# A change to a kernel

A Trainium2 kernel in raw Bass. Each change is traced through the code before it is run; then its result is given, and at the end why.

## The inputs

From the reference program:

~~~python
kernel_name = 'mk_flamingo_gated_d2_seqx_r8_79eb75'
~~~

The reference program's inputs, by name, type and shape:

~~~text
x: float32 [16, 128, 256]
ctx_2048: float32 [16, 128, 256]
g_xattn: float32 [2]
g_ffn: float32 [2]
L0_xattn_ssm_kernel: float32 [16, 256]
L0_xattn_D: float32 [16]
L0_ffn_w12: float32 [8, 256, 256]
L0_ffn_w3: float32 [8, 256, 128]
L0_ffn_router_w: float32 [8, 256]
L0_ffn_expert_bias: float32 [8]
L0_ffn_sw1: float32 [1024, 256]
L0_ffn_sw2: float32 [1024, 256]
L0_ffn_sw3: float32 [256, 1024]
L1_ffn_Wr: float32 [32, 256]
L1_ffn_br: float32 [32]
L1_ffn_W1: float32 [32, 128, 256]
L1_ffn_W2: float32 [32, 256, 128]
L1_ffn_Ws1: float32 [256, 256]
L1_ffn_Ws2: float32 [256, 256]
~~~

## The kernel

This version passes the check below. Parts that the changes do not touch are left out, as marked.

~~~python
from contextlib import ExitStack
import concourse.bass as bass
from concourse import mybir
F32 = mybir.dt.float32
F32R = mybir.dt.float32r
BF16 = mybir.dt.bfloat16
ALU = mybir.AluOpType
ACT = mybir.ActivationFunctionType
AX_X = mybir.AxisListType.X
P = 128
NB = 16
D = 256
T = NB * P
NH0, HD0 = 16, 8
NH1, HD1 = 16, 16
# ... lines 16 to 19 left out
SCALE1 = HD1 ** -0.5
ROUTE_SCALE = 2.5
BLK = 512
# ... lines 23 to 28 left out
class Steps:
    def __init__(self, sem, start=0):
        self.sem, self.n = sem, start
    def up(self, ins, by=1):
        ins.then_inc(self.sem, by)
        self.n += by
        return self.n
def ap_of(view, offset, dims):
    return bass.AP(view.tensor, view.offset + offset, [list(view.ap[0])] + dims)
def build(nc, x, ctx_win, k_blk, v_rows, g_x, g_f, kpad, d_skip, wu0, rw0, eb0, wu1, rw1, br1,
          ident_c, anti_c, identb_c, causal_c, out):
    top = ExitStack()
    with top:
        def sb(name, shape, dt=F32, ctx=top):
# ... lines 43 to 51 stand in the diff
        rstd = sb("rstd", [P, NB])
        ident = sb("ident", [P, P])
        tg = sb("tg", [P, 4])
        router = {tag: (sb(f"router_{tag}", [P, 2, E]), sb(f"router_bias_{tag}", [P, E])) for tag, E in (("f0", E0), ("f1", E1))}
        mhalf = sb("mhalf", [P, NB])
        vpe = sb("vpe", [P, NB])
        nmean = sb("neg_mean", [P, NB])
        nshift = sb("neg_mean_scaled", [P, NB])
        gates0 = nc.dram_tensor("gates0", (E0, T), F32, kind="Internal").ap()
        gates1 = nc.dram_tensor("gates1", (E1, T), F32, kind="Internal").ap()
        s_x = [sem(f"x_loaded{i}") for i in range(4)]
        s_c = sem("identity_loaded")
        s_tl = sem("gates_loaded")
        s_tg = sem("gate_tanh")
# ... lines 66 to 72 left out
        def keep_clock(pe, bank_, n):
            for _ in range(n):
                pe.matmul(bank_[:, 0:P], ident[:], ident[:], start=True, stop=True)
        deviation_sems = {p: (sem(f"{p}_moments"), sem(f"{p}_var_ready"), sem(f"{p}_rstd_ready")) for p in ("a", "f0", "c", "f1")}
        shift_sems = {p: (sem(f"{p}_mean_negated"), sem(f"{p}_shift_ready")) for p in ("a", "c")}
        shift_sems["f1"] = shift_sems["a"]
        SHIFT0 = {"a": 0, "c": 0, "f1": 2}
        def part_of(phase, part):
            first = BPB if phase == "a" else 2 * BPB
            return slice(first, NB) if part else slice(0, first)
        def variances(dve, phase, part):
            moments_made, ready, _ = deviation_sems[phase]
            bs = part_of(phase, part)
# ... lines 86 to 88 left out
            dve.wait_ge(moments_made, part + 1)
            dve.tensor_scalar(vpe[:, bs], mv[:, bs, 1], EPS, None, ALU.add).then_inc(ready, 1)
        def deviations(pool, phase, part):
            _, ready, done = deviation_sems[phase]
            bs = part_of(phase, part)
            pool.wait_ge(ready, part + 1)
            pool.tensor_tensor(rstd[:, bs], vpe[:, bs], mhalf[:, bs], ALU.pow).then_inc(done, 1)
        def negated(dve, phase, part):
            bs = part_of(phase, part)
            dve.tensor_scalar(nmean[:, bs], mv[:, bs, 0], -1.0, None, ALU.mult).then_inc(shift_sems[phase][0], 1)
        def shifts(pool, phase, part):
            bs = part_of(phase, part)
            pool.wait_ge(shift_sems[phase][0], SHIFT0[phase] + part + 1)
            pool.wait_ge(deviation_sems[phase][2], part + 1)
            pool.tensor_tensor(nshift[:, bs], nmean[:, bs], rstd[:, bs], ALU.mult).then_inc(shift_sems[phase][1], 1)
        pa = ExitStack()
        with pa:
            NG, NQ = NB // BPB, NB
            WIN, COLS, KR = 16, 52, 4
            CW = sb("ctx_windows", [P, NG, 4, 2, 16, WIN], ctx=pa)
            KV = sb("pair_products", [P, KR, 2, 16, COLS], ctx=pa)
# ... lines 110 to 134 left out
            x_bank = bk(7)
            REDUCE_AT = {2: 0, 3: 1, 4: 2, 5: 3}
            TURN_AT = {5: 0, 6: 1}
            def acc_bank(b):
                return bk(7 if b >= NB - BPB and b % 2 else 6)[:, 0:D]
            with nc.Block() as block:
                @block.sync
                def _(sp):
                    xv = x.rearrange("(b p) d -> p b d", p=P)
                    def rows(i):
                        sp.dma_start(X[:, 4 * i:4 * i + 4, :], xv[:, 4 * i:4 * i + 4, :]).then_inc(s_x[i], 16)
                    def kernel_table(hq):
                        src = bass.AP(kpad.tensor, kpad.offset + 4 * hq * 384, [[1, P], [384, 4], [1, D]])
                        sp.dma_start(TM[:, 4 * hq:4 * hq + 4, :], src).then_inc(s_kt[hq], 16)
                    def window_quad(hq):
                        sp.dma_start(CW[:, 0, hq].rearrange("p c n w -> p (c n w)"), ctx_win[0, :, hq]).then_inc(s_cq[hq], 16)
                    def window_group(g):
                        sp.dma_start(CW[:, g].rearrange("p q c n w -> p (q c n w)"),
# ... lines 153 to 155 left out
                    rows(0)
# ... lines 157 to 159 left out
                    for i in range(1, NG):
                        rows(i)
                    for g in range(1, NG):
                        window_group(g)
                    for tag, rw, rbias in (("f0", rw0, eb0), ("f1", rw1, br1)):
                        sp.dma_start(router[tag][0][:], rw.rearrange("(c p) e -> p c e", p=P)).then_inc(s_rl, 16)
                        sp.dma_start(router[tag][1][:], rbias.partition_broadcast(P)).then_inc(s_rl, 16)
                @block.gpsimd
                def _(pool):
# ... lines 169 to 171 left out
                    def ring_free(q):
# ... lines 173 to 177 left out
                        if q >= KR:
                            pool.wait_ge(s_y, 2 * (q - KR) + 2)
                    def pairs(q):
                        ring_free(q)
                        win = CW[:, q // 4, q % 4].rearrange("p c n w -> p (c n w)")
                        dst = KV[:, q % KR].rearrange("p c n e -> p (c n e)")
# ... lines 184 to 192 left out
                    pairs(0)
                    pairs(1)
# ... lines 195 to 197 left out
                    pairs(2)
                    pairs(3)
                    for q in range(1, NQ + 1):
                        if q + 3 < NQ:
                            pairs(q + 3)
# ... lines 203 to 210 left out
                def _(act):
                    act.dma_start(ident[:], ident_c).then_inc(s_c, 16)
# ... lines 213 to 216 left out
                    def q_windows(g, half):
# ... lines 218 to 220 left out
                        src = x_bank.rearrange("p (b h i) -> p h b i", b=BPB, i=HD0)
                        for copy in range(2):
                            last = act.activation(qx[:, g % 2, half, :, :, copy, :], src, ACT.Copy)
                        last.then_inc(s_qx, 1)
                    def squares(q):
# ... lines 226 to 230 left out
                        if q >= KR:
                            act.wait_ge(s_y, 2 * (q - KR) + 2)
                        win = CW[:, g, hq].rearrange("p c n w -> p (c n) w")
                        dst = KV[:, q % KR].rearrange("p c n e -> p (c n) e")
                        act.activation(dst[:, :, 0:8], win[:, :, 3:11], ACT.Square).then_inc(s_sq, 1)
                    def normed(g):
# ... lines 237 to 240 left out
                        for j in range(BPB):
                            b = BPB * g + j
                            last = act.activation(xn[:, g % 2, j, :], X[:, b, :], ACT.Identity, bias=nshift[:, b:b + 1],
                                                  scale=rstd[:, b:b + 1])
# ... lines 245 to 254 left out
                    for q in range(NQ - KR):
                        squares(q + KR)
# ... lines 257 to 262 left out
                def _(pe):
                    def turn(g, half):
# ... lines 265 to 267 left out
                        for j in range(BPB):
                            last = pe.transpose(x_bank[:, j * P:(j + 1) * P], xn[:, g % 2, j, half * P:(half + 1) * P], ident[:])
                        last.then_inc(s_xt, 1)
                    def convolve(g, hq, half):
# ... lines 272 to 280 left out
                        for hh in range(4):
                            h = 4 * hq + hh
                            o = ap_of(bank[n % 3][:, hh // 2, :], 256 * (hh % 2), [[64, BPB], [1, COLS]])
                            def moving(c):
                                return KV[:, q % KR, c, 4 * hh:4 * hh + 4, :]
# ... lines 286 to 291 left out
                    def reduce(b):
# ... lines 293 to 296 left out
                        for half in range(2):
                            for k in range(4):
                                last = pe.matmul(acc_bank(b)[:, half * P:(half + 1) * P], Z[:, g % 2, half, j, k, :], ident[:],
# ... lines 300 to 303 left out
                    keep_clock(pe, bk(6), 16)
# ... lines 305 to 317 left out
                def _(dve):
                    st = Steps(s_st)
                    def input_moments(i):
                        dve.wait_ge(s_x[i], 16)
                        for b in range(4 * i, 4 * i + 4):
                            st.up(dve.bn_stats(stats[:, b, :], X[:, b, :]))
                    def table(hq):
                        dve.wait_ge(s_kt[hq], 16)
                        for h in range(4 * hq, 4 * hq + 4):
                            last = dve.scalar_tensor_tensor(TM[:, h, 0:P], anti[:], dbc[:, h:h + 1], TM[:, h, 0:P], ALU.mult, ALU.add)
                        last.then_inc(s_td, 1)
                    def weigh(g, hq, half):
                        n = 8 * g + 2 * hq + half
                        dve.wait_ge(s_y, n + 1)
                        if hq == 0:
# ... lines 333 to 339 stand in the diff
                            dve.tensor_tensor(ap_of(dst, 1024 * j + 32 * hq, [[8, 4], [P, 5], [1, 8]]),
                                              ap_of(src, 64 * j, [[256, 4], [11, 5], [1, 8]]),
                                              ap_of(q, 16 * j, [[64, 4], [1, 5], [1, 8]]), ALU.mult)
                            last = dve.tensor_tensor(ap_of(dst, 1024 * j + 32 * hq + 5 * P, [[8, 4], [P, 3], [1, 8]]),
                                                     ap_of(src, 64 * j + 30, [[256, 4], [-10, 3], [1, 8]]),
                                                     ap_of(q, 16 * j + 5, [[64, 4], [1, 3], [1, 8]]), ALU.mult)
                        last.then_inc(s_z, 1)
                    def residual(b):
                        dve.wait_ge(s_ac, b + 1)
                        dve.scalar_tensor_tensor(X[:, b, :], acc_bank(b), tg[:, 0:1], X[:, b, :], ALU.mult, ALU.add).then_inc(s_xd, 1)
                        dve.wait_ge(s_xd, b + 1)
                        dve.bn_stats(stats[:, b, :], X[:, b, :]).then_inc(s_sd, 1)
                    dve.wait_ge(s_ca, 32)
                    table(0)
# ... lines 354 to 360 left out
                    for g in range(NG):
                        for r in range(8):
                            weigh(g, r // 2, r % 2)
                            if g == 0 and r < 3:
                                input_moments(r + 1)
                            if g == 0 and r == 3:
                                dve.wait_ge(s_st, st.n)
                                variances(dve, "a", 1)
                                negated(dve, "a", 1)
                            if g > 0 and r in REDUCE_AT:
                                residual(BPB * (g - 1) + REDUCE_AT[r])
                            if g == 2 and r == 6:
                                dve.wait_ge(s_sd, 2 * BPB)
                                variances(dve, "f0", 0)
# ... lines 375 to 381 stand in the diff
        KM = sb("k_blocks_sb", [P, KLR, 4 * P], ctx=pn)
        K1 = sb("k_blocks_hi", [P, KR, 4 * P], F32R, pn)
# ... lines 384 to 390 stand in the diff
        s_kl = s_cq + s_cg[0:2]
        s_vl = [s_cg[2], s_kt[0]]
        LOADED = 16
        s_cc = sem("c_causal_loaded")
        s_k1 = sem("c_k_hi_ready")
        s_k2 = sem("c_k_lo_ready")
        s_n = sem("c_normed")
        s_hi = sem("c_x_hi")
        s_lo = sem("c_x_lo")
        s_xt = sem("c_x_t")
# ... lines 401 to 423 stand in the diff
            if b >= 2:
                act.wait_ge(s_lo, b - 1)
            act.activation(xc[:, b % 2, :], X[:, b, :], ACT.Identity, bias=nshift[:, b:b + 1],
                           scale=rstd[:, b:b + 1]).then_inc(s_n, 1)
        def query_hi(act, b):
# ... lines 429 to 456 stand in the diff
            load_values(sp, 1)
        def attention_ahead_act(act, left):
            if left in (12, 11, 4):
                query_normed(act, {12: 0, 11: 1, 4: 2}[left])
            if left in (11, 10, 3):
                query_hi(act, {11: 0, 10: 1, 3: 2}[left])
            if left in (9, 8, 7, 6):
                key_hi(act, 9 - left)
            if left in (6, 3):
                query_copy(act, {6: 0, 3: 1}[left])
        def attention_ahead_pe(pe, left):
            if left in (8, 5):
                query_turned(pe, {8: 0, 5: 1}[left])
# ... lines 470 to 477 stand in the diff
        class Stage:
            pass
        tail = Stage()
        def feed_forward(pf, tag, E, U, gated, wu, gates, tgcol, route, final):
            F = Stage()
            WC = 768 if gated else 512
            LA = 1 if gated else 4
            LY = 0 if gated else 3
            NS = U - E
            KP_ = 2 * U
            NK = 2 * KP_
            PB = 2 * BPB
            FIRST = 0 if gated else 4
            SPREAD = 0 if gated else 4
# ... lines 492 to 510 left out
            s_lgc = sem(f"{tag}_logits_copied")
# ... lines 512 to 546 left out
            prep = bk(3)
            os_ = ahead_scaled
            def out_turned(pe, p, s, i, dst):
# ... lines 550 to 552 left out
                for j in (2 * i, 2 * i + 1):
                    for c in range(2):
                        last = pe.transpose(dst[:, (j % 2) * D + c * P:(j % 2) * D + (c + 1) * P],
                                            os_[:, s, c, j * P:(j + 1) * P], ident[:])
                last.then_inc(s_ot, 1)
            def out_added(dve, p, s, i, src):
# ... lines 559 to 562 left out
                dve.tensor_tensor(xv, src, xv, ALU.add).then_inc(s_xa, 1)
# ... lines 564 to 567 left out
            def acc(s):
                return bank[2 + s]
# ... lines 570 to 581 left out
            def spread_bank(j):
                return bk((2, 0, 1, 3)[j])
# ... lines 584 to 602 left out
            def weights(sp, Nu):
                if Nu >= S:
                    sp.wait_ge(s_wo, Nu - S + 1)
                sp.dma_start(wraw[:, Nu % S, :], wu[Nu % U]).then_inc(s_wl[Nu % S], 16)
            def w_hi(act, Nu):
# ... lines 608 to 610 left out
                act.activation(whi[:, Nu % S, :], wraw[:, Nu % S, :], ACT.Copy).then_inc(s_wh, 1)
            def w_lo(eng, Nu):
                eng.wait_ge(s_wh, Nu + 1)
                eng.tensor_tensor(wlo[:, Nu % S, :], wraw[:, Nu % S, :], whi[:, Nu % S, :].bitcast(F32),
                                  ALU.subtract).then_inc(s_wo, 1)
            def y_lo(eng, K):
                eng.wait_ge(s_yh, K + 1)
                eng.tensor_tensor(ylo[:, K % S, :], y[:, K % S, :], yhi[:, K % S, :].bitcast(F32),
                                  ALU.subtract).then_inc(s_yl, 1)
            def router_hi(act):
                act.wait_ge(s_rl, 64)
                act.activation(rwh[:].rearrange("p c e -> p (c e)"), rwf[:].rearrange("p c e -> p (c e)"), ACT.Copy).then_inc(s_rw, 1)
            def router_lo(dve):
                dve.wait_ge(s_rw, 1)
                dve.tensor_tensor(rwl[:], rwf[:], rwh[:].bitcast(F32), ALU.subtract).then_inc(s_rw, 1)
            def normed_row(act, m, j):
                b = m * BPB + j
                act.wait_ge(shift_sems[tag][1], SHIFT0[tag] + 1)
                last = act.activation(xn[:, m % 2, j, :], X[:, b, :], ACT.Identity, bias=nshift[:, b:b + 1], scale=rstd[:, b:b + 1])
                if j == BPB - 1:
                    last.then_inc(s_n, 1)
            def transposed(pe, m, c, dst):
                pe.wait_ge(s_n, m + 1)
                for j in range(BPB):
                    last = pe.transpose(dst[:, j * P:(j + 1) * P], xn[:, m % 2, j, c * P:(c + 1) * P], ident[:])
                last.then_inc(s_t, 1)
            def x_hi(act, m, c, src):
                act.wait_ge(s_t, 2 * m + c + 1)
                act.activation(xh[:, c, m * BLK:(m + 1) * BLK], src, ACT.Copy).then_inc(s_h, 1)
            def x_lo(dve, m, c, src):
                dve.wait_ge(s_h, 2 * m + c + 1)
                tok = slice(m * BLK, (m + 1) * BLK)
                dve.tensor_tensor(xl[:, c, tok], src, xh[:, c, tok].bitcast(F32), ALU.subtract).then_inc(s_l, 1)
            def logits_t(pe, m, dst):
                pe.wait_ge(s_l, 2 * m + 2)
                tok = slice(m * BLK, (m + 1) * BLK)
# ... lines 647 to 652 left out
            def logits_t_copy(act, m, src):
# ... lines 654 to 656 left out
                act.activation(lts[:], src[0:E, :], ACT.Copy).then_inc(s_lc, 1)
            def logits(pe, m, dst):
                pe.wait_ge(s_lc, m + 1)
                for j in range(BPB):
                    last = pe.transpose(dst[:, j * E:(j + 1) * E], lts[:, j * P:(j + 1) * P], ident[0:E, 0:E])
                last.then_inc(s_lg, 1)
            def logits_copy(dve, m, src):
# ... lines 664 to 666 left out
                rt.logits(dve, src[:, 0:BPB * E].rearrange("p (b e) -> p b e", e=E),
                          slice((m % 2) * BPB, (m % 2 + 1) * BPB), s_lgc)
            def sync(sp):
                def gate_rows(K):
# ... lines 671 to 675 left out
                    sp.wait_ge(s_gst[blk % 2], 16 * (blk // 2 + 1))
                    if j >= S + SPREAD:
                        sp.wait_ge(s_gu if gated else s_yd, j - S + 1)
                    row = gates[where(K)[2] - NS:where(K)[2] - NS + 1, blk * BLK:(blk + 1) * BLK]
                    sp.dma_start(G[:, j % S, :], row.rearrange("a t -> (a t)").partition_broadcast(P)).then_inc(s_gl[j % S], 16)
                def store_gates(m):
                    sp.wait_ge(s_gc, m + 1)
                    sp.dma_start(gates[:, m * BLK:(m + 1) * BLK], gts[:, m % 2, :]).then_inc(s_gst[m % 2], 16)
                if gated:
                    for Nu in range(S):
                        weights(sp, Nu)
                for K in range(NK):
                    Nu = K // 2
                    if K % 2 == 0 and Nu + S < 2 * U:
                        weights(sp, Nu + S)
# ... lines 691 to 694 left out
                    if not final and K == NK - 16:
                        attention_loads(sp)
                if final:
                    rows = out.rearrange("(b p) d -> p b d", p=P)
                    for i in range(8):
                        sp.wait_ge(s_xa, i + 1)
                        sp.dma_start(rows[:, 2 * i:2 * i + 2, :], X[:, 2 * i:2 * i + 2, :]).then_inc(s_fin, 16)
                    sp.wait_ge(s_fin, 16 * 8)
# ... lines 703 to 713 left out
            def scalar(act):
                def hidden(K):
                    act.wait_ge(s_hg, K + 1)
                    if gated:
                        if K >= S:
                            act.wait_ge(s_yd, K - S + 1)
                        act.activation(r[:, K % S, :], bk(2 * K % 3), ACT.Silu).then_inc(s_ac, 1)
                    else:
                        act.activation(r[:, K % S, :], bk(K % 3), ACT.Relu).then_inc(s_ac, 1)
# ... lines 723 to 727 left out
                def y_hi(K):
# ... lines 729 to 736 left out
                    act.activation(yhi[:, K % S, :], y[:, K % S, :], ACT.Copy).then_inc(s_yh, 1)
                def out_scaled(p, s):
# ... lines 739 to 741 left out
                    for c in range(1 if final and p > 0 and s > 0 else 2):
                        last = act.activation(os_[:, s, c, :], acc(s)[:, c, :], ACT.Copy, scale=tg[:, tgcol:tgcol + 1])
                    last.then_inc(s_os, 1)
                def sigmoid(p):
                    act.wait_ge(s_lgc, 2 * p + 2)
# ... lines 747 to 749 left out
                def gates_t_copy(m):
# ... lines 751 to 753 left out
                    act.activation(gts[:, m % 2, :], prep[0:E, :], ACT.Copy).then_inc(s_gc, 1)
# ... lines 755 to 807 left out
            def vector(dve):
                def gated_y(K):
# ... lines 810 to 818 left out
                    dve.tensor_tensor(y[:, K % S, :], bk((2 * K + 1) % 3), (r if shared(K) else t)[:, K % S, :],
# ... lines 820 to 832 left out
                def residual(p, s, i, src):
                    out_added(dve, p, s, i, src)
                def normed(m):
# ... lines 836 to 838 left out
                    for j in range(BPB):
                        b = m * BPB + j
                        last = dve.tensor_scalar(xn[:, m % 2, j, :], X[:, b, :], mv[:, b, 0:1], rstd[:, b:b + 1],
                                                 ALU.subtract, ALU.mult)
# ... lines 843 to 924 left out
                if final:
                    for i in range(2):
                        residual(1, 0, i, bk(i))
# ... lines 928 to 930 left out
                    for i in range(2):
                        residual(1, 1, i, bk(2 + i))
            def tensor(pe):
                def h_half(K, a):
                    Nu, p, n, s = where(K)
                    o = bk((2 * K + a) % 3) if gated else bk(K % 3)
                    xs = slice(block_of(K) * BLK, (block_of(K) + 1) * BLK)
                    m = 0
                    for c in range(2):
                        wc = slice(a * D + c * P, a * D + (c + 1) * P)
                        for w_, x_ in ((whi, xh), (whi, xl), (wlo, xh)):
                            last = pe.matmul(o, w_[:, Nu % S, wc], x_[:, c, xs], start=(m == 0), stop=(m == 5))
# ... lines 943 to 959 left out
                def o_prod(K):
                    Nu, p, n, s = where(K)
                    pe.wait_ge(s_yl, K + 1)
                    if n == 0:
                        if p > 0:
                            pe.wait_ge(s_os, s + 1)
                        elif gated:
                            pe.wait_ge(s_lgc, s + 1)
                        else:
                            tail.banks_read(pe, s)
                    for c in range(2):
                        wc = slice(WC - D + c * P, WC - D + (c + 1) * P)
# ... lines 972 to 975 left out
                def gates_t(m):
# ... lines 977 to 979 left out
                    for j in range(BPB):
                        last = pe.transpose(prep[0:E, j * P:(j + 1) * P], gt[:, (m % 2) * BPB + j, :], ident[:])
                    last.then_inc(s_gT, 1)
                def gate_spread(K):
# ... lines 984 to 989 left out
                    for j in range(BPB):
                        row = gt[:, s * BPB + j, n - NS:n - NS + 1].broadcast_to((P, P))
                        last = pe.transpose(spread_bank(nth_routed(K))[:, j * P:(j + 1) * P], row, ident[:])
                    last.then_inc(s_gb, 1)
                if gated:
                    keep_clock(pe, bk(0), 10)
                    for c in range(2):
                        transposed(pe, 0, c, prep_bank(0, c))
                    keep_clock(pe, bk(0), 12)
# ... lines 999 to 1013 left out
                for K in range(NK):
# ... lines 1015 to 1019 left out
                    if final and K == NK - 2:
                        pe.wait_ge(s_xa, 4)
                        for i in range(2):
                            out_turned(pe, 1, 0, i, bk(i))
                    if K in prep_at:
                        m, stage = prep_at[K]
                        if stage == "t0":
# ... lines 1027 to 1030 left out
                            else:
                                pe.wait_ge(s_lgc, 3)
# ... lines 1033 to 1055 left out
                if final:
                    for i in range(2):
                        out_turned(pe, 1, 1, i, bk(2 + i))
# ... lines 1059 to 1070 left out
            F.s_l, F.s_lc, F.s_lgc, F.s_rw = s_l, s_lc, s_lgc, s_rw
# ... lines 1072 to 1082 left out
        class Route0:
# ... lines 1084 to 1095 left out
            def logits(self, dve, src, bs, ready):
                dve.tensor_copy(self.lg[:, bs, :], src).then_inc(ready, 1)
            def gates(self, dve):
                def step(ins):
                    dve.wait_ge(self.st.sem, self.st.up(ins))
                step(dve.tensor_tensor(self.pd[:, :, 0:E0], self.sc[:], self.bias[:].unsqueeze(1).broadcast_to((P, 2 * BPB, E0)), ALU.add))
# ... lines 1102 to 1104 left out
                step(dve.tensor_reduce(self.sm[:], self.wt[:], AX_X, ALU.add))
                step(dve.tensor_scalar(self.sm[:], self.sm[:], 1e-9, None, ALU.add))
                step(dve.reciprocal(self.rc[:], self.sm[:]))
            def scaled(self, dve, ready):
                dve.tensor_tensor(self.gt[:], self.wt[:], self.rc[:].unsqueeze(2).broadcast_to((P, 2 * BPB, E0)),
                                  ALU.mult).then_inc(ready, 1)
        class Route1:
# ... lines 1112 to 1129 left out
            def logits(self, dve, src, bs, ready):
                dve.tensor_tensor(self.lg[:, bs, :], src, self.bias[:].unsqueeze(1).broadcast_to((P, BPB, E1)), ALU.add).then_inc(ready, 1)
            def gates(self, dve):
# ... lines 1133 to 1159 left out
                step(dve.tensor_reduce(self.sm[:], self.wt[:], AX_X, ALU.add))
                step(dve.tensor_scalar(self.sm[:], self.sm[:], 1e-20, None, ALU.add))
                step(dve.reciprocal(self.rc[:], self.sm[:]))
                step(dve.tensor_tensor(self.wt[:], self.wt[:], self.rc[:].unsqueeze(2).broadcast_to((P, 2 * BPB, E1)), ALU.mult))
# ... lines 1164 to 1168 left out
        f1 = feed_forward(pg, "f1", E1, U1, False, wu1, gates1, 3, Route1, True)
        pc = ExitStack()
        with pc:
            nmax = sb("max", [P, DR, 4], ctx=pc)
            Ds = sb("shifted_scores", [P, DR, 4, P], ctx=pc)
            PT = sb("probs_t", [P, PR, 4 * P], ctx=pc)
            oT = sb("o_t", [P, 4, P], ctx=pc)
            rden = sb("rden", [P, NH1], ctx=pc)
            ov = sb("o_norm", [P, D], ctx=pc)
            table = sb("exp_table", [P, 1], ctx=pc)
            s_m = sem("c_max")
            s_d = sem("c_shifted")
            s_tt = sem("c_turned")
            s_e = sem("c_exp")
            s_oe = sem("c_out_t_copied")
            s_ot = sem("c_out_ready")
            s_rc = sem("c_inverse_ready")
# ... lines 1186 to 1212 stand in the diff
                pe.wait_ge(s_e, n + 1)
                if t == 0:
                    pe.wait_ge(s_vl[b % 2], LOADED + 16 * (b // 2 + 1))
                    if b > 0:
                        pe.wait_ge(s_oe, b)
                for g in range(4):
                    last = pe.matmul(o_bank[32 * g:32 * g + 32, t * P:(t + 1) * P], V[:, b % 2, 4 * t + g, :],
                                     PT[:, n % PR, g * P:(g + 1) * P], start=True, stop=True, skip_group_check=True)
                last.then_inc(s_pv, 1)
            def out_rows(pe, b):
                pe.wait_ge(s_oe, b + 1)
                if b > 0:
                    pe.wait_ge(s_sc, b)
                for t in range(4):
                    last = pe.transpose(row_bank[:, t * P:(t + 1) * P], oT[:, t, :], ident[:])
                last.then_inc(s_ot, 1)
# ... lines 1229 to 1234 stand in the diff
            def out_copy(act, b):
                act.wait_ge(s_pv, 4 * b + 4)
                if b > 0:
                    act.wait_ge(s_ot, b)
                act.activation(oT[:].rearrange("p t q -> p (t q)"), o_bank, ACT.Copy).then_inc(s_oe, 1)
            def inverse(dve, b):
                dve.wait_ge(s_ot, b + 1)
                dve.reciprocal(rden[:], row_bank.rearrange("p (h d) -> p h d", d=32)[:, :, HD1]).then_inc(s_rc, 1)
            def scaled(dve, b):
                dve.wait_ge(s_rc, b + 1)
                dve.tensor_tensor(ov[:].rearrange("p (h d) -> p h d", d=HD1),
                                  row_bank.rearrange("p (h d) -> p h d", d=32)[:, :, 0:HD1],
                                  rden[:].unsqueeze(2).broadcast_to((P, NH1, HD1)), ALU.mult).then_inc(s_sc, 1)
            def residual(dve, b):
                dve.wait_ge(s_sc, b + 1)
                dve.scalar_tensor_tensor(X[:, b, :], ov[:], tg[:, 1:2], X[:, b, :], ALU.mult, ALU.add).then_inc(s_xd, 1)
            def moments(dve, b):
                dve.wait_ge(s_xd, b + 1)
                dve.bn_stats(stats[:, b, :], X[:, b, :]).then_inc(s_sd, 1)
            def last_rows(dve):
                inverse(dve, NB - 1)
                scaled(dve, NB - 1)
                residual(dve, NB - 1)
                moments(dve, NB - 1)
            tail.out_copy, tail.values, tail.out_rows = out_copy, values, out_rows
            tail.last_rows, tail.banks_read, tail.s_sd = last_rows, banks_read, s_sd
# ... lines 1261 to 1270 stand in the diff
                @block.gpsimd
# ... lines 1272 to 1279 stand in the diff
                            deviations(pool, "c", 1)
                            shifts(pool, "c", 1)
                        if n == 4 * 10:
                            deviations(pool, "f1", 0)
                            shifts(pool, "f1", 0)
                        if n >= NQ - 2:
                            f1.w_lo(pool, n - NQ + 2)
                    f1.gpsimd(pool)
                @block.tensor
                def _(pe):
                    pe.wait_ge(s_cc, 32)
                    scores(pe, 0)
                    scores(pe, 1)
                    f0.out_turned(pe, 1, 0, 0, o_bank)
                    f0.out_turned(pe, 1, 0, 1, row_bank)
                    for n in range(NQ):
                        b, t = n // 4, n % 4
                        turned(pe, n)
                        if n + 2 < NQ:
# ... lines 1299 to 1301 left out
                        if n < NQ - 1:
# ... lines 1303 to 1306 left out
                        if n == 51:
                            pe.wait_ge(f1.s_l, 2)
                        if n == 55:
                            pe.wait_ge(f1.s_lgc, 1)
# ... lines 1311 to 1314 left out
                        if n in (50, 58):
                            pe.wait_ge(f1.s_l, {50: 1, 58: 3}[n])
                        if n == 54:
                            pe.wait_ge(f1.s_lc, 1)
                        if t == 2 and b > 0:
                            out_rows(pe, b - 1)
                        if n in (48, 56):
                            pe.wait_ge(s_sc, b - 1)
                            f1.transposed(pe, b // 2 - 6, 0, row_bank)
                        if n in (49, 57):
                            pe.wait_ge(s_qt, b + 2)
                            f1.transposed(pe, b // 2 - 6, 1, x_bank)
                        if n == 52:
                            pe.wait_ge(s_sc, b - 1)
                            pe.wait_ge(f1.s_rw, 2)
                            f1.logits_t(pe, 0, row_bank)
                        if n == 54:
                            pe.wait_ge(s_qt, b + 2)
                            f1.logits(pe, 0, x_bank)
                        if n == 60:
                            f1.logits_t(pe, 1, x_bank)
                        if n == 62:
                            f1.logits(pe, 1, x_bank)
                    f1.tensor(pe)
                @block.scalar
                def _(act):
                    def probs(n):
# ... lines 1342 to 1348 stand in the diff
                        if t == 0 and b > 0:
                            out_copy(act, b - 1)
                        probs(n)
                        if t == 0 and b > 0 and b + 1 < NB:
                            query_copy(act, b + 1)
                        if n in (49, 57):
                            f1.x_hi(act, b // 2 - 6, 0, row_bank)
                        if n in (50, 58):
                            f1.x_hi(act, b // 2 - 6, 1, x_bank)
                        if n in (53, 61):
                            f1.logits_t_copy(act, b // 2 - 6, {53: row_bank, 61: x_bank}[n])
                        if 42 <= n < 50:
                            f1.normed_row(act, (n - 42) // 4, (n - 42) % 4)
                        if n == 40:
# ... lines 1363 to 1370 stand in the diff
                            query_hi(act, b + 3)
                    f1.scalar(act)
                @block.vector
# ... lines 1374 to 1386 stand in the diff
                    for n in range(NQ):
                        b, t = n // 4, n % 4
                        if n + 1 < NQ:
                            maxima(n + 1)
                        if t == 3 and b > 0:
                            inverse(dve, b - 1)
                        if t == 0 and b > 1:
                            moments(dve, b - 2)
                        if n + 1 < NQ:
                            shifted(n + 1)
                        if n < 3:
                            f0.out_added(dve, 1, (n + 1) // 2, (n + 1) % 2, row_bank)
                        if n == 3:
                            dve.wait_ge(f0.s_xs, NB)
                            variances(dve, "c", 1)
                            negated(dve, "c", 1)
                        if n in (50, 58):
                            f1.x_lo(dve, b // 2 - 6, 0, row_bank)
                        if n in (51, 59):
                            f1.x_lo(dve, b // 2 - 6, 1, x_bank)
                        if n in (55, 63):
                            f1.logits_copy(dve, b // 2 - 6, x_bank)
# ... lines 1409 to 1411 left out
                        if n == 30:
                            f1.constants(dve)
                        if n == 44:
                            f1.router_lo(dve)
                        if n == 4 * 10 - 2:
                            dve.wait_ge(s_sd, 2 * BPB)
                            variances(dve, "f1", 0)
                            negated(dve, "f1", 0)
                    moments(dve, NB - 2)
                    f1.vector(dve)
        pg.close()
        pn.close()
def kernel(**inputs):
    import numpy as np
    import concourse.bacc as bacc
    from concourse.bass_utils import run_bass_kernel_spmd
    a = {k: np.asarray(v) for k, v in inputs.items()}
    x = a["x"].reshape(T, D)
    c = a["ctx_2048"].reshape(T, D)
# ... lines 1431 to 1440 stand in the diff
    values = values.reshape(NB, P, NH1 * 32)
    kpad = np.zeros((NH0, 384), np.float32)
    kpad[:, P - 1:P - 1 + D] = a["L0_xattn_ssm_kernel"]
    def chunks(w):
        return w.T.reshape(2, P, P).transpose(1, 0, 2).reshape(P, 2 * P)
    sw1, sw2, sw3 = a["L0_ffn_sw1"], a["L0_ffn_sw2"], a["L0_ffn_sw3"]
    w12, w3 = a["L0_ffn_w12"], a["L0_ffn_w3"]
    wu0 = [np.concatenate([chunks(sw1[s:s + P]), chunks(sw2[s:s + P]), sw3[:, s:s + P].T], 1) for s in range(0, 1024, P)]
    wu0 += [np.concatenate([chunks(w12[e][:P]), chunks(w12[e][P:]), w3[e].T], 1) for e in range(E0)]
    W1, W2, Ws1, Ws2 = a["L1_ffn_W1"], a["L1_ffn_W2"], a["L1_ffn_Ws1"], a["L1_ffn_Ws2"]
    wu1 = [np.concatenate([chunks(Ws1[s:s + P]), Ws2[:, s:s + P].T], 1) for s in range(0, 256, P)]
    wu1 += [np.concatenate([chunks(W1[e]), W2[e].T], 1) for e in range(E1)]
    p = np.arange(P)
    bf16 = mybir.dt.np(BF16)
    arrays = {
        "x": x, "ctx_win": windows, "k_blk": blocks, "v_rows": values,
        "g_x": a["g_xattn"], "g_f": a["g_ffn"], "kpad": kpad, "d_skip": a["L0_xattn_D"],
        "wu0": np.stack(wu0), "rw0": a["L0_ffn_router_w"].T, "eb0": a["L0_ffn_expert_bias"],
        "wu1": np.stack(wu1), "rw1": a["L1_ffn_Wr"].T, "br1": a["L1_ffn_br"],
        "ident_c": np.eye(P, dtype=np.float32),
        "anti_c": np.ascontiguousarray(np.eye(P, dtype=np.float32)[::-1]),
        "identb_c": np.eye(P, dtype=np.float32).astype(bf16),
        "causal_c": np.tile(np.where(p[None, :] > p[:, None], -1e30, 0.0), (1, 4)).reshape(P, 4, P).astype(bf16),
# ... lines 1464 to 1466 left out
    for name, v in arrays.items():
        v = np.ascontiguousarray(v)
# ... lines 1469 to 1473 left out
    return r.results[0]["out_y"].reshape(NB, P, D)
~~~

## The check

Each version is built for the chip and then run in the instruction-level simulator with its race detector on. The run must end, and the outputs must be finite and agree with the reference within bounds. A version can fail by a data race, a semaphore race, a deadlock, NaN or inf, wrong values, a read of memory that it has not written, or a refusal by the build. The simulator fills memory that was never written with NaN and refuses most reads of bytes that still belong to an earlier tile.

## Change 1, to the kernel above

~~~diff
--- before.py
+++ after.py
@@ -43,9 +43,10 @@
             return ctx.enter_context(nc.sbuf_tensor(name, shape, dt))
         def sem(name):
             return top.enter_context(nc.semaphore(name))
-        bank = [top.enter_context(nc.psum_tensor(f"bank{i}", [P, 2, 512], F32)) for i in range(4)]
+        psum = top.enter_context(nc.psum_tensor("psum", [P, 8, 512], F32))
+        bank = [psum[:, 2 * i:2 * i + 2, :] for i in range(4)]
         def bk(i):
-            return bank[i // 2][:, i % 2, :]
+            return psum[:, i, :]
         X = sb("X", [P, NB, D])
         stats = sb("stats", [P, NB, 6])
         mv = sb("mv", [P, NB, 2])
@@ -333,7 +334,7 @@
                             dve.wait_ge(s_qx, 2 * g + half + 1)
                             if g >= 2:
                                 dve.wait_ge(s_ac, BPB * (g - 1))
-                        src = bank[n % 3][:].rearrange("p a f -> p (a f)")
+                        src = bank[n % 3].rearrange("p a f -> p (a f)")
                         q = qx[:, g % 2, half, 4 * hq:4 * hq + 4].rearrange("p h b d i -> p (h b d i)")
                         dst = Z[:, g % 2, half].rearrange("p b k f -> p (b k f)")
                         for j in range(BPB):
@@ -375,7 +376,7 @@
                     for j in range(BPB):
                         residual(NB - BPB + j)
         pn = ExitStack()
-        KLR, KR, SR, DR, PR = 6, 4, 3, 3, 3
+        KLR, KR, SR, DR, PR = 6, 4, 2, 3, 3
         NQ = 4 * NB
         causal = sb("causal", [P, 4, P], BF16, pn)
         identb = sb("identb", [P, P], BF16, pn)
@@ -384,7 +385,7 @@
         K2 = sb("k_blocks_lo", [P, KR, 4 * P], F32R, pn)
         V = sb("v_slot", [P, 2, NH1, 32], ctx=pn)
         xc = sb("xn_c", [P, 2, D], ctx=pn)
-        xs = sb("xn_split", [P, 2, 4, 2, 64], F32R, pn)
+        xs = sb("xn_split", [P, 2, 4, 4, 2, HD1], F32R, pn)
         Q1 = sb("q_split_t", [P, 2, 4, P], F32R, pn)
         ahead_scaled = sb("out_scaled", [P, 2, 2, BLK], ctx=pn)
         s_sh = shift_sems["c"][1]
@@ -401,23 +402,23 @@
         s_qt = sem("c_q_ready")
         s_s = sem("c_scores")
         s_pv = sem("c_quads_done")
-        x_bank = bk(3)
-        def load_keys(sp, n):
-            if n >= KLR:
-                sp.wait_ge(s_k2, n - KLR + 1)
-            sp.dma_start(KM[:, n % KLR, :], k_blk[n]).then_inc(s_kl[n % KLR], 16)
+        x_bank = bk(5)
+        def load_keys(sp, m):
+            if m >= KLR:
+                sp.wait_ge(s_k2, m - KLR + 1)
+            sp.dma_start(KM[:, m % KLR, :], k_blk[m]).then_inc(s_kl[m % KLR], 16)
         def load_values(sp, b):
             if b >= 2:
                 sp.wait_ge(s_pv, 4 * (b - 2) + 4)
             sp.dma_start(V[:, b % 2].rearrange("p h d -> p (h d)"), v_rows[b]).then_inc(s_vl[b % 2], 16)
-        def key_hi(act, n):
-            act.wait_ge(s_kl[n % KLR], LOADED + 16 * (n // KLR + 1))
-            if n >= KR:
-                act.wait_ge(s_s, n - KR + 1)
-            act.activation(K1[:, n % KR, :], KM[:, n % KLR, :], ACT.Copy).then_inc(s_k1, 1)
-        def key_lo(pool, n):
-            pool.wait_ge(s_k1, n + 1)
-            pool.tensor_tensor(K2[:, n % KR, :], KM[:, n % KLR, :], K1[:, n % KR, :].bitcast(F32),
+        def key_hi(act, m):
+            act.wait_ge(s_kl[m % KLR], LOADED + 16 * (m // KLR + 1))
+            if m >= KR:
+                act.wait_ge(s_s, 2 * (m - KR) + 2)
+            act.activation(K1[:, m % KR, :], KM[:, m % KLR, :], ACT.Copy).then_inc(s_k1, 1)
+        def key_lo(pool, m):
+            pool.wait_ge(s_k1, m + 1)
+            pool.tensor_tensor(K2[:, m % KR, :], KM[:, m % KLR, :], K1[:, m % KR, :].bitcast(F32),
                                ALU.subtract).then_inc(s_k2, 1)
         def query_normed(act, b):
             act.wait_ge(s_sh, b // (2 * BPB) + 1)
@@ -429,28 +430,30 @@
             act.wait_ge(s_n, b + 1)
             if b >= 2:
                 act.wait_ge(s_xt, b - 1)
-            act.activation(xs[:, b % 2, :, 0, :], xc[:, b % 2, :].rearrange("p (q f) -> p q f", q=4),
+            act.activation(xs[:, b % 2, :, :, 0, :], xc[:, b % 2, :].rearrange("p (q h f) -> p q h f", q=4, h=4),
                            ACT.Copy).then_inc(s_hi, 1)
         def query_lo(pool, b):
             pool.wait_ge(s_hi, b + 1)
-            pool.tensor_tensor(xs[:, b % 2, :, 1, :], xc[:, b % 2, :].rearrange("p (q f) -> p q f", q=4),
-                               xs[:, b % 2, :, 0, :].bitcast(F32), ALU.subtract).then_inc(s_lo, 1)
+            pool.tensor_tensor(xs[:, b % 2, :, :, 1, :], xc[:, b % 2, :].rearrange("p (q h f) -> p q h f", q=4, h=4),
+                               xs[:, b % 2, :, :, 0, :].bitcast(F32), ALU.subtract).then_inc(s_lo, 1)
+        def query_bank(b):
+            return bk(3 if b < 2 else 5)
         def query_turned(pe, b):
             pe.wait_ge(s_lo, b + 1)
             if b > 0:
                 pe.wait_ge(s_qt, b)
             for t in range(4):
-                last = pe.transpose(x_bank[:, t * P:(t + 1) * P],
-                                    xs[:, b % 2, t].rearrange("p s f -> p (s f)").bitcast(F32), ident[:])
+                last = pe.transpose(query_bank(b)[:, t * P:(t + 1) * P],
+                                    xs[:, b % 2, t].rearrange("p h s f -> p (h s f)").bitcast(F32), ident[:])
             last.then_inc(s_xt, 1)
         def query_copy(act, b):
             act.wait_ge(s_xt, b + 1)
             if b >= 2:
                 act.wait_ge(s_s, 4 * (b - 1))
-            act.activation(Q1[:, b % 2].rearrange("p t q -> p (t q)"), x_bank, ACT.Copy, scale=SCALE1).then_inc(s_qt, 1)
+            act.activation(Q1[:, b % 2].rearrange("p t q -> p (t q)"), query_bank(b), ACT.Copy, scale=SCALE1).then_inc(s_qt, 1)
         def attention_loads(sp):
-            for n in range(KLR):
-                load_keys(sp, n)
+            for m in range(KLR):
+                load_keys(sp, m)
             sp.dma_start(causal[:], causal_c).then_inc(s_cc, 16)
             sp.dma_start(identb[:], identb_c).then_inc(s_cc, 16)
             load_values(sp, 0)
@@ -470,8 +473,8 @@
         def attention_ahead_pool(pool):
             query_lo(pool, 0)
             query_lo(pool, 1)
-            for n in range(KR):
-                key_lo(pool, n)
+            for m in range(KR):
+                key_lo(pool, m)
             query_lo(pool, 2)
         s_wl = [sem(f"w_loaded{i}") for i in range(S)]
         s_gl = [sem(f"g_loaded{i}") for i in range(S)]
@@ -1186,27 +1189,40 @@
             s_sc = sem("c_out_scaled")
             s_xd = sem("c_residual")
             s_sd = sem("c_moments_done")
-            def s_bank(n):
-                return bk(n % SR)
+            def s_half(n, a):
+                return psum[:, 2 * (n % SR) + a, 0:2 * P]
+            def s_quad(n):
+                return psum[:, 2 * (n % SR):2 * (n % SR) + 2, 0:2 * P].rearrange("p a (h k) -> p a h k", k=P)
             o_bank, row_bank = bk(6), bk(7)
-            def turn_bank(n):
-                return bk(4 + n % 2)
+            turn_bank = bk(4)
             def scores(pe, n):
                 b, t = n // 4, n % 4
+                if n == 0:
+                    pe.wait_ge(s_cc, 32)
                 if n >= SR:
                     pe.wait_ge(s_d, n - SR + 1)
-                pe.matmul(s_bank(n), identb[:], causal[:].rearrange("p h k -> p (h k)"), start=True, stop=False)
-                pe.wait_ge(s_k2, n + 1)
                 if t == 0:
                     pe.wait_ge(s_qt, b + 1)
-                pe.matmul(s_bank(n), Q1[:, b % 2, t, :], K1[:, n % KR, :], start=False, stop=False)
-                pe.matmul(s_bank(n), Q1[:, b % 2, t, :], K2[:, n % KR, :], start=False, stop=True).then_inc(s_s, 1)
+                if n == 1:
+                    pe.wait_ge(s_qt, 2)
+                if n % 2 == 0:
+                    pe.wait_ge(s_k2, n // 2 + 1)
+                for a in range(2):
+                    pe.matmul(s_half(n, a), identb[:], causal[:, 2 * a:2 * a + 2, :].rearrange("p h k -> p (h k)"),
+                              start=True, stop=False)
+                for part in (K1, K2):
+                    for a in range(2):
+                        rows = slice(64 * a, 64 * a + 64)
+                        last = pe.matmul(s_half(n, a), Q1[rows, b % 2, t, :],
+                                         part[rows, n // 2 % KR, n % 2 * 2 * P:(n % 2 + 1) * 2 * P],
+                                         start=False, stop=(part is K2))
+                last.then_inc(s_s, 1)
             def turned(pe, n):
                 pe.wait_ge(s_d, n + 1)
-                if n >= 2:
-                    pe.wait_ge(s_e, n - 1)
+                if n >= 1:
+                    pe.wait_ge(s_e, n)
                 for g in range(4):
-                    last = pe.transpose(turn_bank(n)[:, g * P:(g + 1) * P], Ds[:, n % DR, g, :], ident[:])
+                    last = pe.transpose(turn_bank[:, g * P:(g + 1) * P], Ds[:, n % DR, g, :], ident[:])
                 last.then_inc(s_tt, 1)
             def values(pe, n):
                 b, t = n // 4, n % 4
@@ -1229,6 +1245,7 @@
             def banks_read(pe, s):
                 if s == 0:
                     pe.wait_ge(s_e, NQ)
+                    pe.wait_ge(f1.s_lgc, 2)
                 else:
                     pe.wait_ge(s_oe, NB)
                     pe.wait_ge(s_sc, NB)
@@ -1261,10 +1278,11 @@
             with nc.Block() as block:
                 @block.sync
                 def _(sp):
-                    for n in range(KLR, NQ):
-                        load_keys(sp, n)
-                        if n % 4 == 0 and n // 4 >= 2:
-                            load_values(sp, n // 4)
+                    load_values(sp, 2)
+                    for m in range(KLR, NQ // 2):
+                        load_keys(sp, m)
+                        if m % 2 == 0:
+                            load_values(sp, m // 2)
                     for Nu in range(S):
                         f1.weights(sp, Nu)
                     f1.sync(sp)
@@ -1272,8 +1290,8 @@
                 def _(pool):
                     for n in range(NQ):
                         b, t = n // 4, n % 4
-                        if n + KR < NQ:
-                            key_lo(pool, n + KR)
+                        if n % 2 == 0 and n // 2 + KR < NQ // 2:
+                            key_lo(pool, n // 2 + KR)
                         if t == 3 and b + 3 < NB:
                             query_lo(pool, b + 3)
                         if n == 4:
@@ -1342,7 +1360,7 @@
                         act.wait_ge(s_tt, n + 1)
                         if n >= PR:
                             act.wait_ge(s_pv, n - PR + 1)
-                        act.activation(PT[:, n % PR, :], turn_bank(n), ACT.Exp).then_inc(s_e, 1)
+                        act.activation(PT[:, n % PR, :], turn_bank, ACT.Exp).then_inc(s_e, 1)
                     act.activation(table[:], tg[:, 0:1], ACT.Exp)
                     for n in range(NQ):
                         b, t = n // 4, n % 4
@@ -1363,8 +1381,8 @@
                             f1.router_hi(act)
                         if n >= NQ - 4:
                             f1.w_hi(act, n - NQ + 4)
-                        if n + KR < NQ:
-                            key_hi(act, n + KR)
+                        if n % 2 == 0 and n // 2 + KR < NQ // 2:
+                            key_hi(act, n // 2 + KR)
                         if t == 2 and b + 3 < NB:
                             query_normed(act, b + 3)
                         if t == 3 and b + 3 < NB:
@@ -1374,13 +1392,13 @@
                 def _(dve):
                     def maxima(n):
                         dve.wait_ge(s_s, n + 1)
-                        dve.tensor_reduce(nmax[:, n % DR, :], s_bank(n).rearrange("p (h k) -> p h k", k=P), AX_X, ALU.max).then_inc(s_m, 1)
+                        dve.tensor_reduce(nmax[:, n % DR, :], s_quad(n), AX_X, ALU.max).then_inc(s_m, 1)
                     def shifted(n):
                         dve.wait_ge(s_m, n + 1)
                         if n >= DR:
                             dve.wait_ge(s_tt, n - DR + 1)
-                        dve.tensor_tensor(Ds[:, n % DR], s_bank(n).rearrange("p (h k) -> p h k", k=P),
-                                          nmax[:, n % DR, :].unsqueeze(2).broadcast_to((P, 4, P)), ALU.subtract).then_inc(s_d, 1)
+                        dve.tensor_tensor(Ds[:, n % DR].rearrange("p (a h) k -> p a h k", a=2), s_quad(n),
+                                          nmax[:, n % DR, :].rearrange("p (a h) -> p a h", a=2).unsqueeze(3).broadcast_to((P, 2, 2, P)), ALU.subtract).then_inc(s_d, 1)
                     maxima(0)
                     shifted(0)
                     f0.out_added(dve, 1, 0, 0, o_bank)
@@ -1431,10 +1449,11 @@
     windows = c.reshape(4, BPB, NH0, HD0, D)[:, :, :, (5 + np.arange(16)) % HD0, ::-1].reshape(4, BPB, 4, 4, 16, 2, P)
     windows = windows.transpose(0, 6, 2, 5, 3, 1, 4).reshape(4, P, 4, 512)
     heads = c.reshape(NB, P, 4, 4, HD1).transpose(0, 2, 3, 4, 1)
-    blocks = np.zeros((NB, 4, 2, 4, HD1, 4, P), np.float32)
-    for h in range(4):
-        blocks[:, :, :, h, :, h, :] = heads[:, :, None, h]
-    blocks = blocks.reshape(NB * 4, P, 4 * P)
+    blocks = np.zeros((NB * 2, 2, 2, 2, 2, HD1, 2, P), np.float32)
+    pairs = heads.reshape(NB * 2, 2, 2, 2, HD1, P)
+    for h in range(2):
+        blocks[:, :, :, h, :, :, h, :] = pairs[:, :, :, h, None]
+    blocks = blocks.transpose(0, 2, 3, 4, 5, 1, 6, 7).reshape(NB * 2, P, 4 * P)
     values = np.zeros((NB, P, NH1, 32), np.float32)
     values[:, :, :, :HD1] = c.reshape(NB, P, NH1, HD1)
     values[:, :, :, HD1] = 1.0
~~~

### Trace

1. The diff, hunk by hunk.
 - PSUM becomes one tensor `psum` [P, 8, 512]. `bank[i]` and `bk(i)` are views of it, and `weigh` takes the view without `[:]`.
 - `SR` goes from 3 to 2. `xs` is reshaped to [P,2,4,4,2,16].
 - `x_bank` moves from bank 3 to bank 5. Keys are indexed by `m`, two score quads per block, so there are 32 blocks.
 - `query_hi`, `query_lo`, `query_turned` and `query_copy` use the new layout, with bank 3 for b<2 and bank 5 after.
 - `scores` writes two halves to banks 2*(n%2)+a, and the two halves contract over 64 rows each.
 - `turn_bank` is the single bank 4, and `turned` waits `s_e >= n`.
 - `banks_read` also waits `f1.s_lgc >= 2`.
 - SP's load loop, Pool's `key_lo` and ACT's `key_hi` calls step by blocks.
 - `maxima` and `shifted` read `s_quad(n)`. The host builds the packed `blocks`.

2. PSUM views. `bank[3]` is banks 6 and 7, as before. `rearrange("p a f -> p (a f)")` merges 2×512 contiguous floats, so `ap_of` keeps the same offsets. This closes.

3. Does bank 3 collide between early queries and score 1? `scores(1)` writes banks 2 and 3. `query_copy(1)` reads bank 3 and raises `s_qt` to 2. The line `if n == 1: pe.wait_ge(s_qt, 2)` stands before the matmuls. Score 0 uses banks 0 and 1, whose f0 readers precede the last `s_yl` that `o_prod` waits on. This closes.

4. Score ring of two. `scores(n)` for n≥2 waits `s_d >= n-1`, which means `shifted(n-2)` is done, and that is the last reader of the slot. PE issues `scores(n+2)` after `turned(n)`, which already waited `s_d >= n+1`. DVE's `maxima(n+1)` needs `scores(n+1)`, issued at PE trip n-1. There is no cycle here.

5. Row tiles. Half a=0 uses rows 0–63 into bank 2*(n%2), and a=1 uses rows 64–127 into the next bank. The Trainium skill's tensor-engine tiling and PSUM text forbids different row tiles in one bank at the same time; here the two banks differ. Each bank has its own `start=True`, so no group clears another's bits. The final increment is on the last matmul, and matmuls complete in program order by the Trainium skill's page on TensorE. This closes.

6. Host layout. Rows of a block are (a, h, part, d): 2·2·2·16 = 128. `xs` for quad t is flattened (h, s, f) = 4·2·16 = 128, so rows 64a..64a+63 hold heads 2a and 2a+1, matching. Columns are (quad parity, h, k) = 2·2·128, and the slice `n % 2 * 2 * P` picks the parity. The high and low query parts meet the same key copy. Values agree.

7. `maxima` operand. The output is [P,4] and the input [P,2,2,128] reduces to 4 values in the same order. Element counts agree. Whether the builder wants equal ranks is not shown, and the Trainium skill does not say. It remains a small risk of refusal. `shifted` has three free dimensions on each operand, as `weigh` has.

8. `turn_bank`. `turned(n)` waits `s_e >= n`, so exp(n-1) has read bank 4. f1's first accumulator covers banks 4 and 5; `s_e >= NQ` and `f1.s_lgc >= 2` cover exp 63 and the `x_bank` logits of m=1. This closes. Where PE issues `values` is left out, except that `values(n)` begins with `pe.wait_ge(s_e, n + 1)`.

9. The key ring. `attention_loads` loads m = 0..5 and values 0 and 1. `attention_ahead_act` runs `key_hi` for 9-left, so m = 0..3. In the ACT loop, `if n % 2 == 0 ...: key_hi(act, n // 2 + KR)` with KR = 4 gives n=0 → m=4, n=2 → m=5, n=4 → m=6, n=6 → m=7. It comes after `probs(n)` of the same trip. `key_hi(m)` waits `s_kl[m % 6]` at 16 + 16*(m//6+1). For m=7 that is `s_kl[1] >= 48`: 16 from the earlier window load, 16 from key 1, and the last 16 only from load 7.

10. SP's order in the attention block. First comes `load_values(sp, 2)`, which waits `s_pv >= 4`. Does this stall anything? Keys 0..5 cover quads 0..11, and key 6 is wanted only at ACT trip 4, after exp(3). `values(3)` needs exp(3), so `s_pv` reaches 4 and SP goes on. This closes.
 Next, m=6: `load_keys(6)` waits `s_k2 >= 1`, met. Then `m % 2 == 0` gives `load_values(sp, 3)`, which waits `s_pv >= 4*(3-2)+4 = 8`. Only after this does the loop reach m=7 and issue `load_keys(7)`.

11. Can `s_pv` reach 8? Each `values` call adds 1, so 8 requires `values(7)`, which waits `s_e >= 8`. The eighth `s_e` increment is `probs(7)` at ACT trip 7. ACT must first finish trip 6, whose `key_hi(act, 7)` waits for load 7. Load 7 stands behind SP's wait for `s_pv >= 8`. The chain is:
 - ACT trip 6 waits for key load 7.
 - SP waits at `load_values(3)` for `values(7)`.
 - PE's `values(7)` waits for exp(7), which is behind ACT trip 6.
 This is a closed cycle.

12. Is there an escape? No other printed line issues block 7: `attention_loads` stops at `KLR` = 6. SP is in order and `sp.wait_ge` stands ahead of the DMA. The placement of `values` on PE does not matter, since its own wait names exp(7). In the general case `load_values(b)` needs exp(4b-5), while key 2b+1 is wanted at ACT trip 4b-6, one trip before. In the old code key 13, behind `load_values(3)`, was wanted at ACT trip 9, after exp(7), so the old order had room; the doubled key reach in quads removed it.

13. Remaining places. Pool's `key_lo(7)` waits `s_k1 >= 8` and stalls with ACT. The final `load_values(15)` would follow key 30, so the coverage of value blocks 2..15 is complete; only the order is wrong.

14. Weighing. The cycle of step 11 holds on every schedule and is met early, at attention quad 6. The rank question of step 7 is only possible. Bank reuse and waits otherwise close. The forecast is a hang with SP, ACT and PE waiting on one another.

Verdict before the run: it deadlocks (chance of passing: 4 in 100).

### Result

The version deadlocked.

~~~text
DeadlockException: Deadlock detected!
simulate(): machine quiescent with 34 timeline(s) still parked — deadlock:
  core 0 I-10579: parked on SemWait { wait: SyncWait { sync_type: semaphore, id: 160, ant_name: Some("c_scores"), wait_mode: sem_ge_imm, wait_value: Some(11), wait_reg: None }, receive_overhead_ns: 7 }
  core 0 I-4300: parked on SemWait { wait: SyncWait { sync_type: semaphore, id: 161, ant_name: Some("c_quads_done"), wait_mode: sem_ge_imm, wait_value: Some(8), wait_reg: None }, receive_overhead_ns: 0 }
  core 0 I-4916: parked on SemWait { wait: SyncWait { sync_type: semaphore, id: 153, ant_name: Some("c_k_hi_ready"), wait_mode: sem_ge_imm, wait_value: Some(8), wait_reg: None }, receive_overhead_ns: 35 }
[cut]
~~~

## Trying a fix

Step 11 of the trace found this cycle. In the message `c_quads_done` parked at 8 is SP in `load_values(sp, 3)`, and `c_k_hi_ready` parked at 8 is Pool in `key_lo(pool, 7)`. `c_scores` at 11 is `maxima(10)`, starved behind them. The listing is cut.

~~~diff
--- before.py
+++ after.py
@@ -1282,5 +1282,5 @@
                     for m in range(KLR, NQ // 2):
                         load_keys(sp, m)
-                        if m % 2 == 0:
+                        if m % 2 == 1:
                             load_values(sp, m // 2)
                     for Nu in range(S):
~~~

Key 2b+1 now goes out before `load_values(b)`, whose wait needs exp(4b-5). The next key, 2b+2, is wanted at ACT trip 4b-4, after that exp. Odd m from 7 to 31 still load value blocks 3 to 15, and block 2 stays ahead of the loop. No count changes. The risk is a fault after quad 7 that the hang hid, in the bank moves or in where left-out lines issue `values`. Chance of passing: 86 in 100.

The patched version passed the check.

The run confirms that sending block 2b+1 ahead of `load_values(b)` breaks the cycle, and that no second fault shows in the simulator; the patched version was not run on a chip. The patch cures the fault. The change stays whole and no wait is added or loosened. It gives up only the request for value block b ahead of key block 2b+1. `load_values(sp, 2)` needs no mending: `values(3)` can come before key 6 is wanted.

## Why change 1 failed

The rule comes from the code: each queue stops at its wait, so a load behind a wait must not be wanted before the awaited increment can be made. In the original kernel a block fed one quad, and key 13, the first behind `load_values(3)`, was wanted at trip 9, after exp(7). A chip would hang too; the Trainium skill's page on hangs names unsatisfiable semaphore waits as a cause.

The trace in hindsight. Steps 9 to 11 decided it. Step 4's place of `scores(n+2)` on PE rested on left-out lines, and step 8 left the place of `values` open; step 12 rightly showed that this place is immaterial to the cycle. Step 7's doubt about operand ranks is settled for this builder, since the program was built and ran, and the patched version keeps those operands. Step 3 named the f0 readers of banks 0 and 1 but did not check those of bank 2; the patched version shows no fault there in the simulator.

To carry over. When a change packs more work into each DMA block on an in-order queue, recompute for each wait in the load loop which later load stands behind it, and whether the consumer wants that load before it can supply the awaited increment.
